# A change to a kernel

A Trainium2 kernel in Tile for eight cores. Each change is traced through the code before it is run; then its result is given, and at the end why.

## The inputs

From the reference program:

~~~python
kernel_name = 'mk_seq_postln_d1_jaxref_r2_810fc7'
_drawn_inputs = setup_float32
def setup_float32(seed: int=0):
    np.random.seed(seed)
    _w = jnp.asarray
    def _L0_attn_setup():
        import jax, jax.numpy as jnp
        import numpy as np
        NUM_HEADS = 16
        key = jax.random.key(0)
        kx, kq, kk, kv = jax.random.split(key, 4)
        N, S, D = (2, 2048, 512)
        scale = 1.0 / np.sqrt(D)
        x = jax.random.normal(kx, (N, S, D), dtype=jnp.float32)
        Wq = jax.random.normal(kq, (D, D), dtype=jnp.float32) * scale
        Wk = jax.random.normal(kk, (D, D), dtype=jnp.float32) * scale
        Wv = jax.random.normal(kv, (D, D), dtype=jnp.float32) * scale
        return {'x': x, 'Wq': Wq, 'Wk': Wk, 'Wv': Wv}
    _L0_attn_in = _L0_attn_setup()
    def _L0_ffn_setup():
        import jax, jax.numpy as jnp
        import numpy as np
        MAX_VAL = 100.0
        key = jax.random.key(0)
        k1, k2, k3 = jax.random.split(key, 3)
        B, S, D_IN, D_OUT = (4, 4096, 512, 512)
        x = jax.random.normal(k1, (B, S, D_IN), dtype=jnp.float32)
        weights = jax.random.normal(k2, (D_OUT, D_IN), dtype=jnp.float32)
        scale = jnp.ones((D_OUT,), dtype=jnp.float32)
        bias = jax.random.normal(k3, (D_OUT,), dtype=jnp.float32)
        return {'x': x, 'weights': weights, 'scale': scale, 'bias': bias}
    _L0_ffn_in = _L0_ffn_setup()
    _d = {'L0_attn_x': _L0_attn_in['x'], 'L0_attn_Wq': _L0_attn_in['Wq'], 'L0_attn_Wk': _L0_attn_in['Wk'], 'L0_attn_Wv': _L0_attn_in['Wv'], 'L0_ffn_weights': _L0_ffn_in['weights'], 'L0_ffn_scale': _L0_ffn_in['scale'], 'L0_ffn_bias': _L0_ffn_in['bias']}
    _x0 = _d['L0_attn_x']
    _d['L0_attn_x'] = jax.random.normal(jax.random.fold_in(jax.random.key(0), 1), (4, 2048, 512), dtype=_x0.dtype)
    del _x0
    return _d
def setup_float32(seed=0):
    import zlib
    import numpy as np
    out = dict(_drawn_inputs(seed))
    spreads = {'L0_ffn_scale': (1.0, 0.2)}
    factors = {}
    for name, (base, spread) in spreads.items():
        noise = np.random.default_rng([zlib.crc32(name.encode()), seed]).standard_normal(out[name].shape)
        drawn = base * np.exp(spread * noise) if base else spread * noise
        out[name] = jnp.asarray(drawn.astype(out[name].dtype))
    for name, factor in factors.items():
        out[name] = (out[name] * factor).astype(out[name].dtype)
    return out
def setup_inputs():
    return {k: jnp.asarray(v).astype(jnp.bfloat16) for k, v in setup_float32(0).items()}
~~~

## The kernel

This version passes the check below.

~~~python
from concourse import mybir, bass
from concourse.libnrt import PhysicalAddress, get_dma_mask_from_physical, logical_to_physical_core_id
N_CORES = 8
BLOCKS = [(0, 0, 512), (0, 512, 256), (0, 768, 256), (1, 0, 256), (1, 256, 256), (1, 512, 256),
          (2, 0, 256), (2, 256, 256), (3, 0, 256), (3, 256, 256), (2, 512, 256), (3, 512, 256),
          (1, 768, 256), (2, 768, 128), (3, 768, 128), (2, 896, 128), (3, 896, 128)]
RING = 24
SW = 15
DIRECT = 12
def input_shard_spec():
    return {}
def kernel(tc, ins, outs):
    nc = tc.nc
    bf = mybir.dt.bfloat16
    f32 = mybir.dt.float32
    ACT = mybir.ActivationFunctionType
    ALU = mybir.AluOpType
    ET = mybir.EngineType
    PSUM = bass.MemoryType.PSUM
    x = ins["L0_attn_x"]
    Wq, Wk, Wv = ins["L0_attn_Wq"], ins["L0_attn_Wk"], ins["L0_attn_Wv"]
    Wf, fs, fb = ins["L0_ffn_weights"], ins["L0_ffn_scale"], ins["L0_ffn_bias"]
    out = outs[0]
    out_rows = out[:, :, :].rearrange("n s d -> (n s) d").rearrange("(r t p) d -> t p r d", r=8, p=128)
    of = out[:, :, :].rearrange("n s d -> (n s) d")
    scale = 1.0 / (32.0 ** 0.5)
    xf = x[:, :, :].rearrange("n s d -> (n s) d")
    pid = nc.sync.partition_id()
    own = nc.sync.snap(pid * 1024)
    oth = nc.sync.snap((pid // 2) * 2048 + ((pid + 1) % 2) * 1024)
    import contextlib
    with contextlib.ExitStack() as es:
        ces = es.enter_context(contextlib.ExitStack())
        const = es.enter_context(tc.tile_pool(name="const", bufs=1))
        work = es.enter_context(tc.tile_pool(name="work", bufs=3))
        psA = es.enter_context(tc.tile_pool(name="psA", bufs=1, space=PSUM))
        p1s = contextlib.ExitStack()
        psB = {"w": 2}
        psO = es.enter_context(tc.tile_pool(name="psO", bufs=1, space=PSUM))
        psB["p"] = p1s.enter_context(tc.tile_pool(name="psB1", bufs=1, space=PSUM))
        Wqk = const.tile([128, 8, 512], bf, name="Wqk")
        WqT, WkT = Wqk[:, 0:4, :], Wqk[:, 4:8, :]
        WvT = const.tile([128, 4, 512], bf, name="WvT")
        WfT = const.tile([128, 4, 512], bf, name="WfT")
        xTs = [const.tile([128, 8, 512], bf, name=f"xT{j}") for j in range(2)]
        xT = [xTs[j // 2][:, 4 * (j % 2):4 * (j % 2) + 4, :] for j in range(4)]
        KT = const.tile([128, 4, 2048], bf, name="KT")
        QT = const.tile([128, 4, 1024], bf, name="QT")
        V = const.tile([128, 16, 512], bf, name="V")
        ring = const.tile([128, RING, 512], bf, name="ring")
        xr = const.tile([128, 8, 512], bf, name="xr")
        w0 = [ring[:, 16 + i, :] for i in range(3)]
        scb = const.tile([128, 512], bf, name="scb")
        brow = const.tile([128, 512], bf, name="brow")
        orow = const.tile([128, 128], bf, name="orow")
        ident = const.tile([128, 128], bf, name="ident")
        sel = const.tile([128, 4], bf, name="sel")
        ones = const.tile([128, 32], bf, name="ones")
        rall = const.tile([128, 128], f32, name="rall")
        mhalf = const.tile([128, 4], f32, name="mhalf")
        epst = const.tile([128, 1], f32, name="epst")
        nc.scalar.preload_act_table_set("natural_log_exp_and_others")
        nc.sync.dma_start(out=w0[0], in_=Wk[0:128, :])
        nc.sync.dma_start(out=w0[1], in_=Wq[0:128, :])
        nc.sync.dma_start(out=xr[:, 0:4, :], in_=xf[bass.ds(own, 512), :].rearrange("(t p) d -> p t d", p=128))
        nc.sync.dma_start(out=w0[2], in_=Wv[0:128, :])
        def load_wT(dst, src, r0, r1):
            for c in range(4):
                nc.sync.dma_start_transpose(dst[:, c, r0:r1], src[r0:r1, c * 128:(c + 1) * 128])
        def load_xT(ck):
            base = own if ck < 2 else oth
            for c in range(4):
                nc.sync.dma_start_transpose(xT[ck][:, c, :],
                                            xf[bass.ds(base + (ck % 2) * 512, 512), c * 128:(c + 1) * 128])
        load_xT(1)
        load_xT(2)
        load_xT(3)
        load_wT(WqT, Wq, 128, 512)
        load_wT(WkT, Wk, 128, 512)
        load_wT(WvT, Wv, 128, 512)
        load_wT(WfT, Wf, 0, 512)
        nc.sync.dma_start(out=xr[:, 4:8, :], in_=xf[bass.ds(own + 512, 512), :].rearrange("(t p) d -> p t d", p=128))
        warm = const.tile([128, 256], bf, name="warm")
        nc.vector.memset(warm[:], 0.0)
        nc.gpsimd.memset(ident[:], 0.0)
        nc.gpsimd.affine_select(out=ident[:], in_=ident[:], compare_op=ALU.not_equal, fill=1.0,
                                base=0, pattern=[[-1, 128]], channel_multiplier=1)
        nc.vector.memset(ones[:], 1.0)
        nc.vector.memset(mhalf[:], -0.5)
        nc.vector.memset(epst[:], 1e-5)
        nc.gpsimd.memset(sel[:], 0.0)
        nc.gpsimd.affine_select(out=sel[:], in_=sel[:], compare_op=ALU.not_equal, fill=1.0,
                                base=0, pattern=[[-32, 4]], channel_multiplier=1)
        nc.vector.memset(brow[:], 0.0)
        nc.vector.memset(orow[:], 0.0)
        nc.vector.memset(orow[0:1, :], 1.0)
        nc.gpsimd.dma_start(out=brow[0:1, :], in_=fb[:].rearrange("(a d) -> a d", a=1))
        nc.gpsimd.dma_start(out=scb[:], in_=fs[:].rearrange("(a d) -> a d", a=1).to_broadcast([128, 512]))
        late = []
        def later(fn):
            late.append(fn)
        def run_late():
            while late:
                late.pop(0)()
        late2 = []
        def later2(fn):
            late2.append(fn)
        def run_late2():
            run_late()
            while late2:
                late2.pop(0)()
        def misc(shape=(128, 512)):
            run_late()
            return psO.tile(list(shape), f32, name="misc", tag="misc")
        def proj_K(g, ck, ps=None):
            p = ps if ps is not None else misc()
            for c in range(4):
                nc.tensor.matmul(p[:, :], lhsT=WkT[:, c, g * 128:(g + 1) * 128], rhs=xT[ck][:, c, :],
                                 start=(c == 0), stop=(c == 3))
            later(lambda: nc.vector.tensor_copy(KT[:, g, ck * 512:(ck + 1) * 512], p[:, :]))
        def proj_Q(g, j, act=False, ps=None):
            p = ps if ps is not None else misc()
            for c in range(4):
                nc.tensor.matmul(p[:, :], lhsT=WqT[:, c, g * 128:(g + 1) * 128], rhs=xT[j][:, c, :],
                                 start=(c == 0), stop=(c == 3))
            if act:
                nc.scalar.copy(QT[:, g, j * 512:(j + 1) * 512], p[:, :])
            else:
                later(lambda: nc.vector.tensor_copy(QT[:, g, j * 512:(j + 1) * 512], p[:, :]))
        def proj_V(g, ck, ps=None):
            p = (misc() if ps is None else ps)[:, :].rearrange("p (a b) -> p a b", a=4)
            for i in range(4):
                for c in range(4):
                    nc.tensor.matmul(p[:, i, :], lhsT=xT[ck][:, c, i * 128:(i + 1) * 128],
                                     rhs=WvT[:, c, g * 128:(g + 1) * 128],
                                     start=(c == 0), stop=(c == 3), skip_group_check=True)
            later(lambda: nc.vector.tensor_copy(V[:, ck * 4:(ck + 1) * 4, g * 128:(g + 1) * 128], p))
        def prep_ffn(c):
            t = work.tile([128, 512], bf, name="wsgn", tag="wsgn")
            nc.vector.tensor_scalar(t[:], WfT[:, c, :], scalar1=0.0, scalar2=2.0, op0=ALU.is_ge, op1=ALU.mult)
            nc.vector.scalar_tensor_tensor(WfT[:, c, :], t[:], -1.0, scb[:], op0=ALU.add, op1=ALU.mult)
        units = []
        ustart = []
        for bi, (g, q0, qn) in enumerate(BLOCKS):
            m = 512 // qn
            ustart.append(len(units))
            for kg in range(16 // m):
                for h in range(4):
                    units.append((bi, g, kg, h, q0, qn, m))
        ustart.append(len(units))
        n_units = len(units)
        chunks = []
        s = 0
        while s < n_units:
            for sz in (3, 2 if len(chunks) < 2 * SW else 3):
                e = min(s + sz, n_units)
                chunks.append((s, e))
                s = e
        uit = {}
        for ci, (a, b) in enumerate(chunks):
            for u in range(a, b):
                uit[u] = ci // 2
        S_tiles = {}
        pvt = {}
        def emit_S(ci):
            s, e = chunks[ci]
            if s == e:
                return
            t = bank(ci % 2)
            S_tiles[ci] = t
            mm = max(units[u][6] for u in range(s, e))
            for k in range(mm):
                for u in range(s, e):
                    bi, g, kg, h, q0, qn, m = units[u]
                    if k >= m:
                        continue
                    kt = kg * m + k
                    nc.tensor.matmul(t[:, u - s, k * qn:(k + 1) * qn],
                                     lhsT=KT[32 * h:32 * h + 32, g, kt * 128:(kt + 1) * 128],
                                     rhs=QT[32 * h:32 * h + 32, g, q0:q0 + qn],
                                     start=True, stop=True, skip_group_check=True)
        def emit_exp(ci):
            s, e = chunks[ci]
            t = S_tiles.pop(ci, None)
            a = s
            while a < e:
                b = min(e, (a // RING + 1) * RING)
                nc.scalar.activation(ring[:, a % RING:a % RING + (b - a), :], t[:, a - s:b - s, :], ACT.Exp, scale=scale)
                a = b
        def emit_PV(s, e):
            for u in range(s, e):
                bi, g, kg, h, q0, qn, m = units[u]
                if kg == 0 and h == 0:
                    acc = psO.tile([128, 512], f32, name="acc", tag="acc")
                    if qn == 512:
                        pvt[bi] = (acc[:, :], psB["p"].tile([128, 512], f32, name="sm", tag="sm")[:, :])
                    else:
                        pvt[bi] = (acc[:, 0:256], acc[:, 256:512])
            mm = max(units[u][6] for u in range(s, e))
            for k in range(mm):
                for u in range(s, e):
                    bi, g, kg, h, q0, qn, m = units[u]
                    if k >= m:
                        continue
                    kt = kg * m + k
                    pv = pvt[bi][0]
                    nc.tensor.matmul(pv[32 * h:32 * h + 32, 0:qn],
                                     lhsT=V[:, kt, g * 128 + h * 32:g * 128 + h * 32 + 32],
                                     rhs=ring[:, u % RING, k * qn:(k + 1) * qn],
                                     start=(kt == 0), stop=(kt == 15), skip_group_check=True)
        def emit_add(o):
            bi, g, kg, h, q0, qn, m = units[o * 8]
            r0 = (o * 8) % RING
            if bi >= DIRECT:
                return None
            pa = work.tile([128, 2048], bf, name="pa", tag="pa", bufs=2)
            if m == 1:
                nc.vector.tensor_tensor(pa[:].rearrange("p (a b) -> p a b", a=4), ring[:, r0:r0 + 4, :],
                                        ring[:, r0 + 4:r0 + 8, :], op=ALU.add)
            else:
                nc.vector.tensor_tensor(pa[:].rearrange("p (a b) -> p a b", a=8), ring[:, r0:r0 + 8, 0:256],
                                        ring[:, r0:r0 + 8, 256:512], op=ALU.add)
            return pa
        def emit_sum(o, pa):
            bi, g, kg, h, q0, qn, m = units[o * 8]
            sm = pvt[bi][1]
            n_o = (16 // m) * 4 // 8
            oo = o - ustart[bi] // 8
            if pa is None:
                todo = []
                for a in range(2):
                    for k in range(m):
                        todo.append([ring[:, (o * 8 + a * 4 + hh) % RING, k * qn:(k + 1) * qn] for hh in range(4)])
            elif m == 1:
                todo = [[pa[:, hh * 512:(hh + 1) * 512] for hh in range(4)]]
            else:
                parts = 256 // qn
                todo = []
                for a in range(2):
                    for k in range(parts):
                        todo.append([pa[:, (a * 4 + hh) * 256 + k * qn:(a * 4 + hh) * 256 + (k + 1) * qn] for hh in range(4)])
            for i, row in enumerate(todo):
                for hh in range(4):
                    nc.tensor.matmul(sm[32 * hh:32 * hh + 32, 0:qn], lhsT=ones[:], rhs=row[hh],
                                     start=(qn == 512 and oo == 0 and i == 0),
                                     stop=(oo == n_o - 1 and i == len(todo) - 1),
                                     skip_group_check=True)
        def group_evac(bi, g, q0, qn, act=False):
            pv, sm = pvt.pop(bi)
            aT = work.tile([128, 512], bf, name="aT", tag="aT", bufs=2)
            sT = work.tile([128, 512], bf, name="sT", tag="sT", bufs=2)
            nc.vector.tensor_scalar(sT[:, 0:qn], sm[:, 0:qn], scalar1=1e38, scalar2=None, op0=ALU.min)
            if act:
                nc.scalar.copy(aT[:, 0:qn], pv[:, 0:qn])
            else:
                nc.vector.tensor_copy(aT[:, 0:qn], pv[:, 0:qn])
            return aT, sT
        def rows_sum(bi, qn, sT, p):
            nt = qn // 128
            for t in range(nt):
                nc.tensor.matmul(p[:, t * 4:t * 4 + 4], lhsT=sT[:, t * 128:(t + 1) * 128], rhs=sel[:], start=True, stop=True,
                                 skip_group_check=True)
            rc0 = sum(b[2] // 32 for b in BLOCKS[:bi])
            rc = rall[:, rc0:rc0 + nt * 4].rearrange("p (t h) -> p t h", t=nt)
            later(lambda: nc.vector.reciprocal(rc, p[:, 0:nt * 4].rearrange("p (t h) -> p t h", t=nt)))
            return rc
        def rows_val(bi, g, q0, qn, aT, rc, p):
            nt = qn // 128
            for t in range(nt):
                nc.tensor.matmul(p[:, t * 128:(t + 1) * 128], lhsT=aT[:, t * 128:(t + 1) * 128], rhs=ident[:], start=True,
                                 stop=True, skip_group_check=True)
            t0 = q0 // 128
            def fin():
                an = work.tile([128, 4, 128], f32, name="an", tag="an", bufs=2)
                nc.vector.tensor_tensor(an[:, 0:nt, :].rearrange("p t (h e) -> p t h e", h=4),
                                        p[:, 0:nt * 128].rearrange("p (t h e) -> p t h e", t=nt, h=4),
                                        rc.unsqueeze(3).to_broadcast([128, nt, 4, 32]), op=ALU.mult)
                eng = nc.vector if bi > DIRECT else nc.gpsimd
                eng.tensor_tensor(out=xr[:, t0:t0 + nt, g * 128:(g + 1) * 128], in0=an[:, 0:nt, :],
                                  in1=xr[:, t0:t0 + nt, g * 128:(g + 1) * 128], op=ALU.add)
            later(fin)
        def ln_stats(src, tag, act=False):
            nt = len(src)
            mv = work.tile([128, 4, 2], f32, name="mv" + tag, tag="mv" + tag)
            for t in range(nt):
                st = work.tile([128, 6], f32, name="st", tag="st")
                nc.vector.bn_stats(st[:], src[t])
                nc.vector.bn_aggr(mv[:, t, :], st[:])
            rs = work.tile([128, 4], f32, name="rs" + tag, tag="rs" + tag)
            if act:
                lv = work.tile([128, 4], f32, name="lv" + tag, tag="lv" + tag)
                nc.scalar.activation(lv[:, 0:nt], mv[:, 0:nt, 1], ACT.Ln, bias=epst[:, 0:1])
                nc.scalar.activation(rs[:, 0:nt], lv[:, 0:nt], ACT.Exp, scale=-0.5)
                return mv, rs
            nc.gpsimd.tensor_scalar(rs[:, 0:nt], mv[:, 0:nt, 1], scalar1=1e-5, scalar2=None, op0=ALU.add)
            nc.gpsimd.tensor_tensor(out=rs[:, 0:nt], in0=rs[:, 0:nt], in1=mhalf[:, 0:nt], op=ALU.pow)
            return mv, rs
        def ln_apply(dst, src, mv, rs, t, eng):
            eng.tensor_scalar(dst, src, scalar1=mv[:, t, 0:1], scalar2=rs[:, t:t + 1],
                                    op0=ALU.subtract, op1=ALU.mult)
        evs = [xTs[0], xTs[1], Wqk] + [const.tile([128, 8, 514 if t == 4 else 512], bf, name=f"ev{t}") for t in range(5)]
        for e in evs[3:]:
            nc.gpsimd.memset(e[:], 0.0)
        evs = [evs[3], evs[4], evs[5], evs[6], evs[0], evs[1], evs[2], evs[7]]
        hb = {}
        hT = {}
        h2 = {}
        l1 = {}
        l2 = {}
        def ln1_stats(t, act=False):
            l1[t] = ln_stats([xr[:, t, :]], "a", act)
        def ln1_apply(t, eng):
            hb[t] = work.tile([128, 512], bf, name="hb", tag="hb", bufs=4)
            ln_apply(hb[t][:], xr[:, t, :], *l1.pop(t), 0, eng)
        def h_tr(t, alloc=misc, act=False):
            p = alloc((128, 4, 128))
            for c in range(4):
                nc.tensor.matmul(p[:, c, :], lhsT=hb[t][:, c * 128:(c + 1) * 128], rhs=ident[:], start=True, stop=True,
                                 skip_group_check=True)
            hT[t] = work.tile([128, 4, 128], bf, name="hT", tag="hT", bufs=2)
            if act:
                nc.scalar.copy(hT[t][:], p[:, :, :])
            else:
                later(lambda: nc.vector.tensor_copy(hT[t][:], p[:, :, :]))
        def ffn(t, alloc=misc, eng=None):
            p = alloc((128, 512))
            nc.tensor.matmul(p[:, :], lhsT=orow[:], rhs=brow[:], start=True, stop=False)
            for c in range(4):
                nc.tensor.matmul(p[:, :], lhsT=hT[t][:, c, :], rhs=WfT[:, c, :], start=False, stop=(c == 3))
            def fin():
                y = work.tile([128, 512], f32, name="y", tag="y", bufs=2)
                nc.vector.tensor_scalar(y[:], p[:, :], scalar1=100.0, scalar2=-100.0, op0=ALU.min, op1=ALU.max)
                h2[t] = work.tile([128, 512], f32, name="h2", tag="h2", bufs=3)
                (eng or nc.gpsimd).tensor_tensor(out=h2[t][:], in0=y[:], in1=hb[t][:], op=ALU.add)
            later(fin)
        def ln2_stats(t, act=False):
            l2[t] = ln_stats([h2[t][:]], "b", act)
        ccs = {}
        guard = {}
        def open_cc():
            cm = tc.collective(replica_groups=[list(range(8))], shared_outs=[e[:] for e in evs], sems=8)
            ccs["cc"] = ces.enter_context(cm)
        def check_range():
            fo = work.tile([128, 514], bf, name="fo7", tag="fo7", bufs=1)
            mx = work.tile([128, 2], f32, name="mx", tag="mx", bufs=1)
            nc.vector.tensor_reduce(mx[:, 0:1], rall[:], axis=mybir.AxisListType.X, op=ALU.max)
            nc.vector.tensor_reduce(mx[:, 1:2], rall[:], axis=mybir.AxisListType.X, op=ALU.min)
            nc.vector.tensor_scalar(mx[:, 1:2], mx[:, 1:2], scalar1=1e-30, scalar2=None, op0=ALU.is_lt)
            nc.vector.scalar_tensor_tensor(fo[:, 512:513], mx[:, 0:1], 1e20, mx[:, 1:2], op0=ALU.is_gt, op1=ALU.max)
            nc.vector.tensor_copy(fo[:, 513:514], fo[:, 512:513])
            guard["fo"] = fo
        def send(t, eng):
            cc = ccs["cc"]
            last = t == 7
            fo = guard["fo"] if last else work.tile([128, 512], bf, name="fo", tag="fo", bufs=3)
            ln_apply(fo[:, 0:512], h2[t][:], *l2.pop(t), 0, eng)
            for arm in tc.SwitchCoreId([ET.Pool]):
                rank = arm.logical % 8
                home = arm.logical - rank
                phys = [logical_to_physical_core_id(home + r, arm.node_id_4, trn_type="TRN2") for r in range(8)]
                masks = [get_dma_mask_from_physical(p, phys[0]) for p in phys]
                pa = PhysicalAddress.from_phys(phys[0], node_id=arm.node_id_4)
                cc.remote_dma(evs[t][:, rank, :], fo[:], remote_sem=cc.sems[t], pid=pa.pnc, routing_id=pa.rid,
                              dma_engine_mask=masks[rank])
                if rank == 0:
                    cc.wait_inc(cc.sems[t], sum(bin(m).count("1") for m in masks), acquire=[evs[t][:]])
            nc.sync.dma_start(out=out_rows[t], in_=evs[t][:, :, 0:512])
        fill = []
        chains = []
        STAGES = [
            (0, 1, lambda t: later2(lambda: ln1_stats(t))),
            (0, 2, lambda t: later2(lambda: ln1_apply(t, nc.vector))),
            (2, 1, lambda t: h_tr(t)),
            (1, 2, lambda t: ffn(t)),
            (0, 1, lambda t: later2(lambda: ln2_stats(t))),
            (0, 1, lambda t: later2(lambda: send(t, nc.vector))),
        ]
        def at(it, fn, kind=1):
            fill.append((it, len(fill), fn, kind))
        def run_fill(it, slot):
            fill.sort(key=lambda z: (z[0], z[1]))
            free = [1]
            def ok(kind):
                if kind == 0:
                    return slot == 1
                if free[0] and (slot == 1 or kind == 2):
                    free[0] = 0
                    return True
                return False
            todo, keep = [], []
            for f in fill:
                (todo if f[0] <= it and ok(f[3]) else keep).append(f)
            fill[:] = keep
            for f in todo:
                f[2]()
            for ch in list(chains):
                due, t, k = ch
                kind, gap, fn = STAGES[k]
                if due > it or not ok(kind):
                    continue
                fn(t)
                ch[0], ch[2] = it + (1 if t == 6 else gap), k + 1
                if ch[2] == len(STAGES):
                    chains.remove(ch)
        def bank(i):
            if i == 0:
                return psA.tile([128, 3, 512], f32, name="SA", tag="SA")
            return psB["p"].tile([128, psB["w"], 512], f32, name="SB", tag="SB")
        with tc.manual_schedule(engines={ET.PE, ET.Activation, ET.DVE}):
            def po(tag):
                return psO.tile([128, 512], f32, name=tag, tag=tag)
            def sm1():
                return psB["p"].tile([128, 512], f32, name="sm", tag="sm")
            wm = po("misc")
            for i in range(14):
                nc.tensor.matmul(wm[:, 0:256], lhsT=warm[:, 0:128], rhs=warm[:, 0:256], start=True, stop=True,
                                 skip_group_check=True)
            def tr4(ps, srcs):
                for i, sr in enumerate(srcs):
                    nc.tensor.matmul(ps[:, i * 128:(i + 1) * 128], lhsT=sr, rhs=ident[:],
                                     start=True, stop=True, skip_group_check=True)
            def as4(ps):
                return ps.rearrange("p (c d) -> p c d", c=4)
            p = po("acc")
            tr4(p, [w0[0][:, c * 128:(c + 1) * 128] for c in range(4)])
            nc.vector.tensor_copy(WkT[:, :, 0:128], as4(p[:]))
            p = sm1()
            tr4(p, [w0[1][:, c * 128:(c + 1) * 128] for c in range(4)])
            nc.scalar.copy(WqT[:, :, 0:128], as4(p[:]))
            spots = [bank(0)[:, 0, :], bank(1)[:, 0, :], po("misc"), po("acc")]
            for c in range(4):
                tr4(spots[c], [xr[:, t, c * 128:(c + 1) * 128] for t in range(4)])
                if c % 2 == 0:
                    nc.vector.tensor_copy(xT[0][:, c, :], spots[c][:, :])
                else:
                    nc.scalar.copy(xT[0][:, c, :], spots[c][:, :])
            proj_K(0, 0, ps=sm1())
            run_late()
            proj_Q(0, 0, act=True, ps=bank(1)[:, 0, :])
            def wv0():
                m0 = po("acc")
                tr4(m0, [w0[2][:, c * 128:(c + 1) * 128] for c in range(4)])
                nc.vector.tensor_copy(WvT[:, :, 0:128], as4(m0[:]))
            at(0, lambda: (wv0(), proj_K(0, 1)))
            for i, fn in enumerate([lambda: proj_V(0, 0, sm1()), lambda: proj_V(0, 1), lambda: proj_K(0, 2),
                                    lambda: proj_V(0, 2), lambda: proj_K(0, 3), lambda: proj_V(0, 3),
                                    lambda: proj_Q(0, 1)]):
                at([1, 3, 4, 6, 7, 9, 11][i], fn)
            first = {1: 3, 2: 6, 3: 8}
            second = {1: 5, 2: 10, 3: 11}
            it_cc = uit[ustart[10]] + 2
            order = []
            for g in range(1, 4):
                u0 = ustart[first[g]]
                order.append((uit[u0] - 3, lambda g=g: proj_Q(g, 0)))
                order.append((min(uit[ustart[second[g]]] - 3, it_cc - 4), lambda g=g: proj_Q(g, 1)))
                for ck in range(4):
                    order.append((uit[u0 + 8 * ck] - 2.5, lambda g=g, ck=ck: proj_K(g, ck)))
                    order.append((uit[u0 + 8 * ck] - 0.5, lambda g=g, ck=ck: proj_V(g, ck)))
            order.sort(key=lambda z: z[0])
            slot = 10.0 ** 9
            for dl, fn in reversed(order):
                slot = min(slot - 1.1, dl)
                at(int(slot), fn)
            for c in range(4):
                at(uit[ustart[8]] + 2 * c, lambda c=c: later2(lambda: prep_ffn(c)), 0)
            at(it_cc, open_cc, 0)
            def tail(st):
                g, q0, qn = BLOCKS[-1]
                cnt = [0]
                def alloc(shape):
                    cnt[0] += 1
                    tg = ["acc", "SA", "misc", "SB"][cnt[0] % 4]
                    if tg == "SA":
                        p = bank(0)[:, 0, :]
                    elif tg == "SB":
                        p = bank(1)[:, 0, :]
                    else:
                        p = po(tg)
                    if len(shape) == 3:
                        n = shape[1] * shape[2]
                        return p[:, 0:n].rearrange("p (a b) -> p a b", a=shape[1])
                    return p
                bi = len(BLOCKS) - 1
                rc = rows_sum(bi, qn, st["s"], alloc((128, 512)))
                run_late()
                rows_val(bi, g, q0, qn, st["a"], rc, alloc((128, 512)))
                run_late()
                steps = [lambda t: ln1_stats(t, True), lambda t: ln1_apply(t, nc.vector),
                         lambda t: h_tr(t, alloc, True), lambda t: ffn(t, alloc, nc.vector),
                         lambda t: ln2_stats(t, True), lambda t: send(t, nc.vector)]
                wd = alloc((128, 512))
                for i in range(7):
                    nc.tensor.matmul(wd[:, :], lhsT=WfT[:, 0, 0:128], rhs=WfT[:, 0, :], start=True, stop=True,
                                     skip_group_check=True)
                run_late2()
                act = [(q0 // 128, 0)] + [(ch[1], ch[2]) for ch in chains]
                while act:
                    nxt = []
                    for t, k in act:
                        steps[k](t)
                        if k == 3 and t == 7:
                            check_range()
                        run_late()
                        if k + 1 < len(steps):
                            nxt.append((t, k + 1))
                    act = nxt
            def block_end(gi, it):
                g, q0, qn = BLOCKS[gi]
                st = {}
                run_late()
                st["a"], st["s"] = group_evac(gi, g, q0, qn, act=gi == len(BLOCKS) - 1)
                def r1():
                    st["r"] = rows_sum(gi, qn, st["s"], misc())
                def r2():
                    rows_val(gi, g, q0, qn, st["a"], st["r"], misc())
                def r12():
                    p = misc()
                    rc = rows_sum(gi, qn, st["s"], p[:, 256:512])
                    rows_val(gi, g, q0, qn, st["a"], rc, p[:, 0:256])
                if gi == len(BLOCKS) - 1:
                    tail(st)
                    return
                if gi == 0:
                    p1s.close()
                    psB["p"] = es.enter_context(tc.tile_pool(name="psB2", bufs=1, space=PSUM))
                    psB["w"] = 3
                    assert it == SW - 1
                    at(it + 1, r1, 2)
                    at(it + 2, r2, 2)
                else:
                    at(it + 1, r12, 2)
                if g == 3:
                    t0, nt = q0 // 128, qn // 128
                    for t in range(nt):
                        chains.append([it + (2 if nt == 1 else 3) + 3 * t, t0 + t, 0])
            n_it = (len(chunks) + 1) // 2
            next_pv = 0
            gi = 0
            pas = []
            it = 0
            while True:
                if 2 * it < len(chunks):
                    emit_S(2 * it)
                    emit_exp(2 * it)
                if it > 0:
                    run_fill(it, 1)
                if 2 * it + 1 < len(chunks):
                    emit_S(2 * it + 1)
                    emit_exp(2 * it + 1)
                if it == 0:
                    run_fill(it, 1)
                if it > 1:
                    for o in pas:
                        emit_sum(*o)
                    pas = []
                while it > 1 and gi < len(BLOCKS):
                    small = gi + 1 >= DIRECT
                    if next_pv == ustart[gi + 1]:
                        block_end(gi, it)
                        gi += 1
                        if not small:
                            break
                        continue
                    avail = chunks[min(2 * it - 1, len(chunks) - 1)][1]
                    e = min(avail // 4 * 4, ustart[gi + 1])
                    if e <= next_pv:
                        break
                    emit_PV(next_pv, e)
                    for o in range(next_pv // 8, e // 8):
                        pa = emit_add(o)
                        if pa is None:
                            emit_sum(o, None)
                        else:
                            pas.append((o, pa))
                    next_pv = e
                    if gi < DIRECT:
                        break
                if gi == len(BLOCKS):
                    break
                run_fill(it, 2)
                run_late2()
                it += 1
        ces.close()
        i32 = mybir.dt.int32
        fl = work.tile([128, 1], bf, name="fl", tag="fl", bufs=1)
        nc.vector.tensor_reduce(fl[:], evs[7][:, :, 512:513].rearrange("p r f -> p (r f)"),
                                axis=mybir.AxisListType.X, op=ALU.max)
        pf = psO.tile([128, 512], f32, name="misc", tag="misc")
        nc.tensor.matmul(pf[0:1, 0:1], lhsT=fl[:], rhs=ones[:, 0:1], start=True, stop=True)
        fi = work.tile([1, 1], i32, name="fi", tag="fi", bufs=1)
        nc.vector.tensor_scalar(fi[:], pf[0:1, 0:1], scalar1=1.0, scalar2=None, op0=ALU.min)
        flag = nc.values_load(fi[0:1, 0:1], min_val=0, max_val=1)
        with tc.If(flag > 0):
            def ps(tag):
                if tag in ("SA", "SB"):
                    return bank(0 if tag == "SA" else 1)
                return psO.tile([128, 512], f32, name=tag, tag=tag)
            def tr4(p, srcs):
                for i, sr in enumerate(srcs):
                    nc.tensor.matmul(p[:, i * 128:(i + 1) * 128], lhsT=sr, rhs=ident[:], start=True, stop=True,
                                     skip_group_check=True)
            nat = evs[1][:, 4:8, :]
            fT = [evs[0][:, 0:4, :], evs[0][:, 4:8, :], evs[1][:, 0:4, :]]
            for W, dst in zip((Wq, Wk, Wv), fT):
                nc.sync.dma_start(out=nat, in_=W[:, :].rearrange("(t p) d -> p t d", p=128))
                for c in range(4):
                    p = ps("misc")
                    tr4(p, [nat[:, t, c * 128:(c + 1) * 128] for t in range(4)])
                    nc.vector.tensor_copy(dst[:, c, :], p[:])
            with tc.For_i(0, 4, 1) as b:
                for hf in range(2):
                    nc.sync.dma_start(out=evs[2 + hf][:], in_=xf[bass.ds(b * 2048 + hf * 1024, 1024), :].rearrange("(t p) d -> p t d", p=128))
                for ck in range(4):
                    for c in range(4):
                        p = ps("misc")
                        tr4(p, [evs[2 + ck // 2][:, 4 * (ck % 2) + t, c * 128:(c + 1) * 128] for t in range(4)])
                        nc.vector.tensor_copy(xT[ck][:, c, :], p[:])
                for ck in range(4):
                    for g in range(4):
                        p = ps("misc")
                        for c in range(4):
                            nc.tensor.matmul(p[:], lhsT=fT[1][:, c, g * 128:(g + 1) * 128], rhs=xT[ck][:, c, :],
                                             start=(c == 0), stop=(c == 3))
                        nc.vector.tensor_copy(KT[:, g, ck * 512:(ck + 1) * 512], p[:])
                        p = ps("misc")
                        for c in range(4):
                            nc.tensor.matmul(p[:], lhsT=xT[ck][:, c, g * 128:(g + 1) * 128], rhs=fT[2][:, c, :],
                                             start=(c == 0), stop=(c == 3))
                        nc.vector.tensor_copy(V[:, 4 * ck + g, :], p[:])
                for hf in range(2):
                    for j in range(2):
                        for g in range(4):
                            p = ps("misc")
                            for c in range(4):
                                nc.tensor.matmul(p[:], lhsT=fT[0][:, c, g * 128:(g + 1) * 128],
                                                 rhs=xT[2 * hf + j][:, c, :], start=(c == 0), stop=(c == 3))
                            nc.vector.tensor_copy(QT[:, g, j * 512:(j + 1) * 512], p[:])
                    with tc.For_i(0, 8, 1) as i:
                        qc = work.tile([128, 4, 128], bf, name="aT", tag="aT", bufs=2)
                        nc.vector.tensor_copy(qc[:], QT[:, :, bass.ds(i * 128, 128)])
                        rows = work.tile([128, 512], f32, name="y", tag="y", bufs=2)
                        for h in range(16):
                            g, r = h // 4, 32 * (h % 4)
                            sa, sb = ps("SA"), ps("SB")
                            for ck in range(4):
                                nc.tensor.matmul((sa[:, ck, :] if ck < 3 else sb[:, 0, :]),
                                                 lhsT=qc[r:r + 32, g, :], rhs=KT[r:r + 32, g, ck * 512:(ck + 1) * 512],
                                                 start=True, stop=True, skip_group_check=True)
                            m3 = work.tile([128, 4], f32, name="m3", tag="rsa")
                            nc.vector.tensor_reduce(m3[:, 0:1], sa[:].rearrange("p a b -> p (a b)"),
                                                    axis=mybir.AxisListType.X, op=ALU.max)
                            nc.vector.tensor_reduce(m3[:, 1:2], sb[:, 0, :], axis=mybir.AxisListType.X, op=ALU.max)
                            nc.vector.tensor_tensor(out=m3[:, 2:3], in0=m3[:, 0:1], in1=m3[:, 1:2], op=ALU.max)
                            nc.vector.tensor_scalar(m3[:, 3:4], m3[:, 2:3], scalar1=-scale, scalar2=None, op0=ALU.mult)
                            pe = work.tile([128, 2048], bf, name="pa", tag="pa", bufs=2)
                            nc.scalar.activation(pe[:, 0:1536], sa[:].rearrange("p a b -> p (a b)"), ACT.Exp,
                                                 scale=scale, bias=m3[:, 3:4])
                            nc.scalar.activation(pe[:, 1536:2048], sb[:, 0, :], ACT.Exp, scale=scale, bias=m3[:, 3:4])
                            sm2 = work.tile([128, 2], f32, name="sm2", tag="lvb")
                            nc.vector.tensor_reduce(sm2[:, 0:1], pe[:], axis=mybir.AxisListType.X, op=ALU.add)
                            nc.vector.reciprocal(sm2[:, 1:2], sm2[:, 0:1])
                            o = ps("acc")
                            for k4 in range(4):
                                p = ps("misc")
                                tr4(p, [pe[:, (4 * k4 + k) * 128:(4 * k4 + k + 1) * 128] for k in range(4)])
                                pT = work.tile([128, 512], bf, name="sT", tag="sT", bufs=2)
                                nc.vector.tensor_copy(pT[:], p[:])
                                for k in range(4):
                                    nc.tensor.matmul(o[:, 0:32], lhsT=pT[:, k * 128:(k + 1) * 128],
                                                     rhs=V[:, 4 * k4 + k, h * 32:(h + 1) * 32],
                                                     start=(k4 == 0 and k == 0), stop=(k4 == 3 and k == 3))
                            nc.vector.tensor_scalar(rows[:, h * 32:(h + 1) * 32], o[:, 0:32], scalar1=sm2[:, 1:2],
                                                    scalar2=None, op0=ALU.mult)
                        hp = work.tile([128, 512], f32, name="h2", tag="h2", bufs=3)
                        nc.vector.tensor_tensor(out=hp[:], in0=rows[:],
                                                in1=evs[2 + hf][:, bass.ds(i, 1), :].rearrange("p a d -> p (a d)"), op=ALU.add)
                        hbf = work.tile([128, 512], bf, name="hb", tag="hb", bufs=4)
                        ln_apply(hbf[:], hp[:], *ln_stats([hp[:]], "a", True), 0, nc.vector)
                        p = ps("misc")
                        tr4(p, [hbf[:, c * 128:(c + 1) * 128] for c in range(4)])
                        hTf = work.tile([128, 512], bf, name="hT", tag="hT", bufs=2)
                        nc.vector.tensor_copy(hTf[:], p[:])
                        p = ps("misc")
                        nc.tensor.matmul(p[:], lhsT=orow[:], rhs=brow[:], start=True, stop=False)
                        for c in range(4):
                            nc.tensor.matmul(p[:], lhsT=hTf[:, c * 128:(c + 1) * 128], rhs=WfT[:, c, :], start=False,
                                             stop=(c == 3))
                        yy = work.tile([128, 512], f32, name="y", tag="y", bufs=2)
                        nc.vector.tensor_scalar(yy[:], p[:], scalar1=100.0, scalar2=-100.0, op0=ALU.min, op1=ALU.max)
                        hq = work.tile([128, 512], f32, name="h2", tag="h2", bufs=3)
                        nc.vector.tensor_tensor(out=hq[:], in0=yy[:], in1=hbf[:], op=ALU.add)
                        ff = work.tile([128, 512], bf, name="fo", tag="fo", bufs=3)
                        ln_apply(ff[:], hq[:], *ln_stats([hq[:]], "b", True), 0, nc.vector)
                        nc.sync.dma_start(out=of[bass.ds(b * 2048 + hf * 1024 + i * 128, 128), :], in_=ff[:])
~~~

## The check

Each version is built for the chip and then run in the instruction-level simulator with its race detector on. The run must end, and the outputs must be finite and agree with the reference within bounds. A version can fail by a data race, a semaphore race, a deadlock, NaN or inf, wrong values, a read of memory that it has not written, or a refusal by the build. The simulator fills memory that was never written with NaN and refuses most reads of bytes that still belong to an earlier tile. Tile gives a tile its slot at its first write; tiles of one tag take their slots in the order in which the code first writes them, while other ready work may be reordered; a deadlock over slots is found when the kernel is built.

## Change 1, to the kernel above

~~~diff
--- before.py
+++ after.py
@@ -3,10 +3,9 @@
 N_CORES = 8
 BLOCKS = [(0, 0, 512), (0, 512, 256), (0, 768, 256), (1, 0, 256), (1, 256, 256), (1, 512, 256),
           (2, 0, 256), (2, 256, 256), (3, 0, 256), (3, 256, 256), (2, 512, 256), (3, 512, 256),
-          (1, 768, 256), (2, 768, 128), (3, 768, 128), (2, 896, 128), (3, 896, 128)]
-RING = 24
+          (1, 768, 128), (2, 768, 128), (3, 768, 128), (1, 896, 128), (2, 896, 128), (3, 896, 128)]
+RING = 32
 SW = 15
-DIRECT = 12
 def input_shard_spec():
     return {}
 def kernel(tc, ins, outs):
@@ -211,8 +210,6 @@
         def emit_add(o):
             bi, g, kg, h, q0, qn, m = units[o * 8]
             r0 = (o * 8) % RING
-            if bi >= DIRECT:
-                return None
             pa = work.tile([128, 2048], bf, name="pa", tag="pa", bufs=2)
             if m == 1:
                 nc.vector.tensor_tensor(pa[:].rearrange("p (a b) -> p a b", a=4), ring[:, r0:r0 + 4, :],
@@ -275,7 +272,7 @@
                 nc.vector.tensor_tensor(an[:, 0:nt, :].rearrange("p t (h e) -> p t h e", h=4),
                                         p[:, 0:nt * 128].rearrange("p (t h e) -> p t h e", t=nt, h=4),
                                         rc.unsqueeze(3).to_broadcast([128, nt, 4, 32]), op=ALU.mult)
-                eng = nc.vector if bi > DIRECT else nc.gpsimd
+                eng = nc.vector if bi == len(BLOCKS) - 1 else nc.gpsimd
                 eng.tensor_tensor(out=xr[:, t0:t0 + nt, g * 128:(g + 1) * 128], in0=an[:, 0:nt, :],
                                   in1=xr[:, t0:t0 + nt, g * 128:(g + 1) * 128], op=ALU.add)
             later(fin)
@@ -377,31 +374,39 @@
         ]
         def at(it, fn, kind=1):
             fill.append((it, len(fill), fn, kind))
-        def run_fill(it, slot):
+        def run_fill(it, heavy, small):
             fill.sort(key=lambda z: (z[0], z[1]))
             free = [1]
+            w = [0]
             def ok(kind):
                 if kind == 0:
-                    return slot == 1
-                if free[0] and (slot == 1 or kind == 2):
+                    return True
+                if free[0] and ((kind == 1 and heavy) or (kind == 2 and small)):
                     free[0] = 0
+                    w[0] += (0, 4, 1)[kind]
                     return True
                 return False
-            todo, keep = [], []
+            todo, keep, go = [], [], []
             for f in fill:
                 (todo if f[0] <= it and ok(f[3]) else keep).append(f)
             fill[:] = keep
             for f in todo:
-                f[2]()
+                go.append(f[2])
             for ch in list(chains):
                 due, t, k = ch
                 kind, gap, fn = STAGES[k]
                 if due > it or not ok(kind):
                     continue
-                fn(t)
-                ch[0], ch[2] = it + (1 if t == 6 else gap), k + 1
+                go.append(lambda fn=fn, t=t: fn(t))
+                ch[0], ch[2] = it + gap, k + 1
                 if ch[2] == len(STAGES):
                     chains.remove(ch)
+            return w[0], go
+        def keep_warm(n):
+            wd = misc()
+            for i in range(n):
+                nc.tensor.matmul(wd[:, :], lhsT=ident[:], rhs=KT[:, 0, 0:512], start=True, stop=True,
+                                 skip_group_check=True)
         def bank(i):
             if i == 0:
                 return psA.tile([128, 3, 512], f32, name="SA", tag="SA")
@@ -460,7 +465,7 @@
             order.sort(key=lambda z: z[0])
             slot = 10.0 ** 9
             for dl, fn in reversed(order):
-                slot = min(slot - 1.1, dl)
+                slot = min(slot - 1.6, dl)
                 at(int(slot), fn)
             for c in range(4):
                 at(uit[ustart[8]] + 2 * c, lambda c=c: later2(lambda: prep_ffn(c)), 0)
@@ -482,6 +487,7 @@
                         return p[:, 0:n].rearrange("p (a b) -> p a b", a=shape[1])
                     return p
                 bi = len(BLOCKS) - 1
+                run_late2()
                 rc = rows_sum(bi, qn, st["s"], alloc((128, 512)))
                 run_late()
                 rows_val(bi, g, q0, qn, st["a"], rc, alloc((128, 512)))
@@ -493,7 +499,6 @@
                 for i in range(7):
                     nc.tensor.matmul(wd[:, :], lhsT=WfT[:, 0, 0:128], rhs=WfT[:, 0, :], start=True, stop=True,
                                      skip_group_check=True)
-                run_late2()
                 act = [(q0 // 128, 0)] + [(ch[1], ch[2]) for ch in chains]
                 while act:
                     nxt = []
@@ -507,9 +512,10 @@
                     act = nxt
             def block_end(gi, it):
                 g, q0, qn = BLOCKS[gi]
+                last = gi == len(BLOCKS) - 1
                 st = {}
                 run_late()
-                st["a"], st["s"] = group_evac(gi, g, q0, qn, act=gi == len(BLOCKS) - 1)
+                st["a"], st["s"] = group_evac(gi, g, q0, qn, act=last)
                 def r1():
                     st["r"] = rows_sum(gi, qn, st["s"], misc())
                 def r2():
@@ -518,7 +524,7 @@
                     p = misc()
                     rc = rows_sum(gi, qn, st["s"], p[:, 256:512])
                     rows_val(gi, g, q0, qn, st["a"], rc, p[:, 0:256])
-                if gi == len(BLOCKS) - 1:
+                if last:
                     tail(st)
                     return
                 if gi == 0:
@@ -533,52 +539,74 @@
                 if g == 3:
                     t0, nt = q0 // 128, qn // 128
                     for t in range(nt):
-                        chains.append([it + (2 if nt == 1 else 3) + 3 * t, t0 + t, 0])
-            n_it = (len(chunks) + 1) // 2
+                        chains.append([it + 3 + 3 * t, t0 + t, 0])
             next_pv = 0
             gi = 0
             pas = []
             it = 0
-            while True:
+            while gi < len(BLOCKS):
+                early = it < SW
+                w, go = run_fill(it, True, False) if early else (0, [])
                 if 2 * it < len(chunks):
                     emit_S(2 * it)
                     emit_exp(2 * it)
                 if it > 0:
-                    run_fill(it, 1)
+                    for fn in go:
+                        fn()
                 if 2 * it + 1 < len(chunks):
                     emit_S(2 * it + 1)
                     emit_exp(2 * it + 1)
                 if it == 0:
-                    run_fill(it, 1)
+                    for fn in go:
+                        fn()
+                adds = []
+                pw = 0
+                burst = False
                 if it > 1:
-                    for o in pas:
-                        emit_sum(*o)
-                    pas = []
-                while it > 1 and gi < len(BLOCKS):
-                    small = gi + 1 >= DIRECT
-                    if next_pv == ustart[gi + 1]:
+                    lastb = gi == len(BLOCKS) - 1
+                    end = ustart[gi + 1]
+                    avail = chunks[min(2 * it - 1, len(chunks) - 1)][1]
+                    e = min(avail // 4 * 4, end)
+                    if next_pv == end:
+                        for o in pas:
+                            emit_sum(*o)
+                            pw += 1
+                        pas = []
                         block_end(gi, it)
                         gi += 1
-                        if not small:
-                            break
-                        continue
-                    avail = chunks[min(2 * it - 1, len(chunks) - 1)][1]
-                    e = min(avail // 4 * 4, ustart[gi + 1])
-                    if e <= next_pv:
-                        break
-                    emit_PV(next_pv, e)
-                    for o in range(next_pv // 8, e // 8):
-                        pa = emit_add(o)
-                        if pa is None:
-                            emit_sum(o, None)
-                        else:
-                            pas.append((o, pa))
-                    next_pv = e
-                    if gi < DIRECT:
-                        break
+                    elif e > next_pv and (early or lastb or e == end or avail - next_pv >= 16):
+                        for o in pas:
+                            emit_sum(*o)
+                            pw += 1
+                        pas = []
+                        e = min(e, next_pv + 16)
+                        pw += (e - next_pv) // 4
+                        burst = e - next_pv > 8
+                        emit_PV(next_pv, e)
+                        adds = list(range(next_pv // 8, e // 8))
+                        next_pv = e
+                        if lastb and e == end:
+                            for o in adds:
+                                emit_sum(o, None)
+                            adds = []
+                            block_end(gi, it)
+                            gi += 1
                 if gi == len(BLOCKS):
                     break
-                run_fill(it, 2)
+                if adds:
+                    o = adds.pop(0)
+                    pas.append((o, emit_add(o)))
+                if early:
+                    w, go = run_fill(it, False, w == 0)
+                else:
+                    w, go = run_fill(it, not burst, True)
+                    if pw + w < 4:
+                        keep_warm(4 - pw - w)
+                for fn in go:
+                    fn()
+                run_late()
+                for o in adds:
+                    pas.append((o, emit_add(o)))
                 run_late2()
                 it += 1
         ces.close()
~~~

### Trace

1. The diff in order.
   - `BLOCKS`: 17 entries become 18. Block 12 `(1,768,256)` splits into indices 12 and 15. `RING` goes from 24 to 32 slots, and `DIRECT` goes.
   - `emit_add`: now always makes a `pa`, also for qn=128.
   - `rows_val`: the engine for the add into `xr` is DVE only for the last block.
   - `run_fill`: takes `heavy, small` and returns weight and closures. `keep_warm` is new and writes a `misc` tile.
   - Projection spacing goes from 1.1 to 1.6.
   - `tail`: `run_late2()` moves to its start.
   - `block_end`: chain start is `it + 3 + 3 * t`.
   - Main loop: at most one PV burst of 16 units per trip, or a `block_end`, with a single `run_fill` slot from it=15.

2. Space. `ring` grows by 8 × 1024 = 8192 bytes per partition. `const` comes to about 159.4 KB and `work` to about 40.7 KB, some 200,200 bytes. The Trainium skill (SBUF page) gives about 208 KiB usable, 212,992 bytes. The margin is about 12 KB.

3. Block arithmetic. Units are 64 + 11·32 + 6·16 = 512, with `ustart[12]`=416, then 432, 448, 464, 480, 496, 512. `rall` columns are the sum of qn/32 = 128, so the 128 columns fit exactly, but only if every block's `rows_sum` runs. For qn=128, `emit_add` adds columns 0:256 to 256:512 (k=0,1 with k=2,3), and `emit_sum` uses `parts` = 2. All four key tiles are counted once.

4. Does a delayed PV let an exp overwrite a ring slot first? Chunks give 5 units per trip for it 0..14 (75 units), then 6, so `avail` = 6·it − 15 from it=15.
   - it=13 runs PV to 64, and it=14 runs `block_end(0)`, which satisfies the assert.
   - it=15: 75−64=11, no PV. it=16: 81, PV 64..80. it=19: 99, PV 80..96. it=20: `block_end(1)`.
   - it=21: 111−96=15, no PV. it=22: PV 96..112, with exps emitted up to 123, a lag of 27.
   
   The worst lag is 27, below 32, and the adds come in the same trip. The ring closes.

5. Accumulation in the shared `acc` bank. `sm` for qn<512 has `start` false, and all four `kt == 0` PV matmuls, one per quadrant, are issued before any sum since `e` is a multiple of 4. Their start clears the bits of the whole bank in that quadrant (the Trainium skill, PSUM page). `pas` is drained before `block_end`. Closed.

6. Are projections now late? The slots come out as Q1_0 at 10, K1_0 at 11, ..., K3_3 at 50, V3_3 at 53, Q3_1 at 59. Heavy work is refused on burst trips (16, 19, 22, 24, 27, 30, 32, 35, 38, 40, 43, 46, 48, 51, 54, 56, 59, ...).
   - K1_3 runs at 21, needed by S at 27.
   - K2_3 runs at 37, needed at 43.
   - K3_2 runs at 50, needed at 53. K3_3 runs at 52, needed at 54.
   - V3_3 runs at 55, needed by PV at 56.
   - Q3_1 runs at 60, before `open_cc` at 63.
   
   Each comes in time, the tightest by one trip.

7. `keep_warm` reads `ident` and `KT[:, 0, 0:512]`, both long written, and writes a `misc` tile that nobody reads. `misc()` runs pending copies first, so it displaces no live tile.

8. End of the schedule: does every `at(it + 1, r12, 2)` get a trip?
   - Block 11: PV at 70 and 72, end at 73.
   - Block 12: it=74 has 429, short of 432. it=75 has 435, PV. End at 76.
   - Block 13: it=77 has 447, 15 units, no. it=78 has 453, PV. End at 79.
   - Block 14: it=80 has 465, PV 448..464. End at 81.
   - Block 15: it=83 has 483, PV. End at 84.
   - Block 16: it=85 has 495, and 495−480=15, no. it=86 has 501, PV 480..496. At it=87, `next_pv == end`, so `block_end(16, 87)`.
   
   That last call queues `at(88, r12, 2)`. The same trip's `run_fill(87, ...)` cannot take it, since it demands `f[0] <= it`.

9. Trip 88. `early` is false, so `go` is `[]` at the top. `gi`=17 is `lastb`. There are 176 chunks (30 + 146), and `avail` = `chunks[175][1]` = 512. So `e` = 512 = `end`, PV 496..512 is emitted, `emit_sum(o, None)` runs for octets 62 and 63, and `block_end(17)` goes to `tail`. Then `if gi == len(BLOCKS): break` comes before the only `run_fill` of that trip, so the entry due at 88 stays in `fill`.

10. Does `tail` flush it? Its `run_late2()` empties `late` and `late2`, not `fill`. `act` takes the last row tile and `chains` only. `block_end` for the last block runs `run_late`, again not `fill`. Nothing after the loop touches `fill`. So `r12` of block 16, `(2, 896, 128)`, is never emitted.

11. What that leaves out. Block 16's `rows_sum` would write `rall[:, rc0:rc0 + 4]` with rc0 = (4096 − 256)/32 = 120. `rall` has no memset, and `reciprocal` is its only writer. Columns 120..123 therefore have no writer. `check_range`, called in `tail` at `k == 3 and t == 7`, reduces `rall[:]` over all 128 columns twice. That is a read of bytes never written, on every schedule. Also, `xr[:, 7, 256:384]` lacks its attention share, so row tile 7 of every core would be finite but off.

12. Could the NaN pass unseen? An `is_gt` or `is_lt` on NaN might give 0 and leave the flag clear, so the output itself need not turn NaN. The unwritten read precedes any output comparison in any case.

13. Forecast. Ring reuse, projections, banks and space hold. The dropped `r12` of block 16 is certain, since the trip numbers are fixed when the kernel is built. It is met first at `check_range`'s reduction over the unwritten `rall` columns 120..123. NaN on the way is the nearest other label, and wrong values in the last row tile follow behind. The expectation is a failure by a read of memory never written.

Verdict before the run: it reads memory that it has not written, or goes out of bounds (chance of passing: 4 in 100).

### Result

The version read memory that it had not written, or went out of bounds.

~~~text
concourse.bass_interp.WorkerFailure: Worker process crashed during simulation: 1 (exit code 1), 2 (exit code 1), 3 (exit code 1), 4 (exit code 1), 5 (exit code 1), 6 (exit code 1), 7 (exit code 1), 8 (exit code 1)
Worker 1 raised RuntimeError: Attempt to read data for sbuf tensor rall_127 (id: 22) accessed memory that's partially uninitialized
(The other workers' errors are in this exception's `raised`, and on stderr.)
~~~

## Trying a fix

Steps 8 to 11 found this fault: `rall_127` in the message is the tile `rall`, partially uninitialized because columns 120..123 belong to block 16's dropped `r12`, queued for trip 88. A repair can emit that entry before `tail`, which also restores `xr[:, 7, 256:384]`.

~~~diff
--- before.py
+++ after.py
@@ -526,4 +526,6 @@
                     rows_val(gi, g, q0, qn, st["a"], rc, p[:, 0:256])
                 if last:
+                    while fill:
+                        fill.pop(0)[2]()
                     tail(st)
                     return
~~~

The drained entry emits block 16's `rows_sum` and `rows_val`; `tail` starts with `run_late2()`, so the reciprocal and the add into `xr` precede `ln1_stats(7)` and `check_range`. All 128 `rall` columns then have a writer. No space is added, and two `aT` and `sT` buffers hold blocks 16 and 17. Projections ran earlier, so only this entry should remain. Row tile 6 enters `tail` at stage 3. The remaining risk is a fault hidden in the sends or outputs. Chance of passing: 87 in 100.

The patched version passed the check.

The run confirms that draining `fill` before `tail` is enough; the patched version was not run on a chip. The patch cures the fault and keeps the change whole. Block 16's `r12` is now emitted behind the last block's PV, sums and evacuation. The place is not forced: by the code, draining just before `emit_PV` in that trip, or inside `tail` ahead of its first `run_late2()`, should also do. Neither was run.

## Why change 1 failed

The deciding rule comes from the code: a closure queued in `fill` for trip n+1 becomes instructions only if something takes it out and calls it once it is due, and in change 1 only `run_fill` does that.

Before the change, `run_fill(it, 1)` stood in each trip ahead of the loop that calls `block_end`, and it accepted kind 2, so an entry due in the last trip could still be taken.

A chip would be harmed too (not run): row tile 7 would lack head group 2's attention term, unless what the unwritten columns hold trips the flag of `check_range` and the code under `tc.If(flag > 0)` computes the output again.

The trace in hindsight. The forecast was right. Steps 8 to 10 decided it, and their counts hold on a recount.

The result settles the doubt of step 12: the simulator refused the read before any output was compared. The lost share in step 11 has the same cause, and the patched version no longer has it. Steps 2, 4 and 6 on space, ring reuse and projections fit the patched version, which keeps that code.

To carry over. When a rewrite of a trip loop moves the places where queued work is taken, or the trip in which the loop ends, check that everything still queued is drained before its results are used, and that every slice of a tile reduced as a whole has a writer.
